# Multi-query attention, then six windowed-attention transformer layers with gated feed-forward and normalisation

A Trainium2 kernel in raw Bass, and a series of changes to it. Each change is traced through the code, then its result is given.

The kernel runs four stages: constants, multi-query attention, `DEPTH` = 6 layers of windowed attention with a gated feed-forward, and an output normalisation. In `mqa_stage` the tensor engine writes score tiles alternately into two PSUM banks, DVE takes `row_max`, and the negated maximum re-enters the transposed scores through two extra query columns. The scalar engine then writes exponentials to `probs`, and the tensor engine multiplies these by `va`, whose column of ones also gives their sums. In `layers_stage` each engine walks its own list of tokens once per cycle, and the feed-forward exchanges PSUM ring slots between the tensor engine and its readers. Most order between engines comes from `Events`, where `at(k, cycle)` is `per` credits, `per` increments for each earlier cycle, and k more.

## The inputs

The reference program's inputs, by name, type and shape:

~~~text
L0_attn_x: float32 [8, 512, 128]
L0_attn_Wq: float32 [128, 128]
L0_attn_bq: float32 [128]
L0_attn_Wk: float32 [128, 8]
L0_attn_bk: float32 [8]
L0_attn_Wv: float32 [128, 8]
L0_attn_bv: float32 [8]
L0_attn_Wo: float32 [128, 128]
L0_attn_bo: float32 [128]
L0_ffn_Wqkv: float32 [6, 128, 3072]
L0_ffn_q_scale: float32 [6, 64]
L0_ffn_k_scale: float32 [6, 64]
L0_ffn_Wo: float32 [6, 1024, 128]
L0_ffn_ln_g: float32 [6, 128]
L0_ffn_ln_b: float32 [6, 128]
L0_ffn_W1: float32 [6, 128, 682]
L0_ffn_b1: float32 [6, 682]
L0_ffn_W2: float32 [6, 341, 128]
L0_ffn_b2: float32 [6, 128]
~~~

## The kernel

This version passes the check below. Parts that the changes do not touch are left out, as marked.

~~~python
from contextlib import ExitStack
import numpy as np
import concourse.bass as bass
from concourse.bass import OrderedEngineSet
from concourse import mybir
from concourse.alu_op_type import AluOpType as ALU
ACT = mybir.ActivationFunctionType
AX = mybir.AxisListType
F32 = mybir.dt.float32
F32R = mybir.dt.float32r
BF16 = mybir.dt.bfloat16
P = 128
B, S, D = 8, 512, 128
TILES = S // P
MQA_H, MQA_D = 16, 8
DEPTH, H, DH = 6, 16, 64
INNER = H * DH
WINDOW = 32
FF = int(D * 4 * 2 / 3)
FC = -(-FF // P)
FR = FF - (FC - 1) * P
BIAS_ROW = 96
QK_SCALE = 8.0
MASKED = -1e30
LOWEST = -3e38
LN_EPS = 1e-5
L2_EPS2 = 1e-24
class Events:
    def __init__(self, semaphore, per):
        self.sem, self.per = semaphore, per
    def at(self, k, cycle):
        return cycle * self.per + (self.per + k)
def rotary_tables():
# ... lines 34 to 44 left out
def constants_stage(nc, c, x_in, credits, arrived):
    with ExitStack() as ctx:
        zeroed = ctx.enter_context(nc.semaphore("zeroed"))
        selected = ctx.enter_context(nc.semaphore("selected"))
        loaded = ctx.enter_context(nc.semaphore("loaded"))
        spread = ctx.enter_context(nc.semaphore("spread"))
        block = ctx.enter_context(nc.Block())
        @block.sync
        def _(sp):
            for b in range(B):
                sp.dma_start(c["x_tok"][:, b * TILES:(b + 1) * TILES, :],
                             x_in[b].rearrange("(t p) d -> p t d", p=P)).then_inc(loaded, 16)
            for e in credits:
                sp.sem_inc(e.sem, e.per)
            sp.wait_ge(selected, 9)
            for n in range(1, P // WINDOW):
                rows = slice(n * WINDOW, (n + 1) * WINDOW)
                for mask in ("mask_win", "mask_first"):
                    sp.dma_start(c[mask][rows, :], c["mask_win"][0:WINDOW, :]).then_inc(spread, 16)
            sp.wait_ge(loaded, 16 * B)
            sp.wait_ge(spread, 16 * 2 * (P // WINDOW - 1))
        @block.vector
        def _(dve):
            nc.vector.memset(arrived["w1"][:, :, :], 0.0)
            nc.vector.memset(arrived["w2"][:, FC - 1, :], 0.0)
            nc.vector.memset(arrived["b1"][:, :, :], 0.0)
            nc.vector.memset(c["ones"][:, :], 1.0)
            nc.vector.memset(c["mean_of"][:, :], 1.0 / D)
            nc.vector.memset(c["minus_half"][:, :], -0.5)
            nc.vector.memset(c["least"][:, 0, :], L2_EPS2 / (QK_SCALE * QK_SCALE))
            nc.vector.memset(c["least"][:, 1, :], L2_EPS2)
            nc.vector.memset(c["ident"][:, :], 0.0)
            nc.vector.memset(c["ident_bf"][:, :], 0.0)
            nc.vector.memset(c["mask_qk"][:, :], 0.0)
            nc.vector.memset(c["mask_kq"][:, :], 0.0)
            nc.vector.memset(c["mask_win"][0:WINDOW, :], 0.0)
            nc.vector.memset(c["mask_first"][0:WINDOW, :], 0.0).then_inc(zeroed, 1)
        @block.gpsimd
        def _(pool):
            pool.wait_ge(zeroed, 1)
            step = [0]
            def select(out, pattern, compare, base, fill, channel):
                nc.gpsimd.affine_select(out=out, in_=out, compare_op=compare, fill=fill, base=base,
                                        pattern=pattern, channel_multiplier=channel).then_inc(selected, 1)
                step[0] += 1
                pool.wait_ge(selected, step[0])
            select(c["ident"][:, :], [[-1, P]], ALU.not_equal, 0, 1.0, 1)
            select(c["ident_bf"][:, :], [[-1, P]], ALU.not_equal, 0, 1.0, 1)
            select(c["mask_qk"][:, :], [[-1, P]], ALU.is_ge, 0, MASKED, 1)
            select(c["mask_kq"][:, :], [[1, P]], ALU.is_ge, 0, MASKED, -1)
            for mask in ("mask_win", "mask_first"):
                own = c[mask][0:WINDOW, :].rearrange("p (h k) -> p h k", k=2 * WINDOW)
                select(own, [[0, 8], [1, 2 * WINDOW]], ALU.is_ge, 0, MASKED, -1)
                select(own, [[0, 8], [-1, 2 * WINDOW]], ALU.is_ge, WINDOW, MASKED, 1)
            select(c["mask_first"][0:WINDOW, :].rearrange("p (h k) -> p h k", k=2 * WINDOW),
                   [[0, 8], [1, 2 * WINDOW]], ALU.is_ge, -WINDOW, MASKED, 0)
SLOTS = 32
AHEAD = 5
GROUPS = MQA_H * SLOTS // P
PER_GROUP = MQA_H // GROUPS
QKV_W = D + 2 * MQA_D
SCORE_SCALE = float(np.float32(1.0) / np.sqrt(np.float32(MQA_D)))
PROB_AT = {0: 0, 1: 512, 3: 896, 2: 1024}
PROB_BANKS = ((0,), (1, 3), (2,))
PROBS_W = 1280
def mqa_events(sem):
    return {
        **{f"{name}{k}": Events(sem(f"a_{name}{k}"), n) for name, n in (("stats", 2), ("var", 1), ("rstd", 1))
           for k in range(3)},
        "v": Events(sem("a_v"), 1),
        "xn": Events(sem("a_xn"), 1), "xnT_full": Events(sem("a_xnT_full"), 1), "xnT": Events(sem("a_xnT"), 1),
        "qkv_full": Events(sem("a_qkv_full"), 2), "hi": Events(sem("a_hi"), 2), "lo": Events(sem("a_lo"), 2),
        "t1_full": Events(sem("a_t1_full"), 5), "t1": Events(sem("a_t1"), 5),
        "s_full": Events(sem("a_s_full"), MQA_H * TILES), "s_max": Events(sem("a_s_max"), MQA_H * TILES),
        "m_hi": Events(sem("a_m_hi"), GROUPS), "m": Events(sem("a_m"), GROUPS),
        "t2_full": Events(sem("a_t2_full"), GROUPS), "t2": Events(sem("a_t2"), GROUPS),
        "st_full": Events(sem("a_st_full"), 3 * MQA_H), "exp": Events(sem("a_exp"), 3 * MQA_H),
        "pv_full": Events(sem("a_pv_full"), GROUPS), "pv": Events(sem("a_pv"), GROUPS),
        "k1": Events(sem("a_k1"), 1),
        "pvT_full": Events(sem("a_pvT_full"), GROUPS), "recip": Events(sem("a_recip"), GROUPS),
        "attn": Events(sem("a_attn"), GROUPS),
        "oT_full": Events(sem("a_oT_full"), 1), "oT": Events(sem("a_oT"), 1), "proj": Events(sem("a_proj"), 1),
        "o": Events(sem("a_o"), 1), "x2": Events(sem("a_x2"), 1), "y": Events(sem("a_y"), 1),
        "yT_full": Events(sem("a_yT_full"), 1), "yT": Events(sem("a_yT"), 1),
    }
def mqa_stage(nc, c, e, weights, residual, first_layer):
    with ExitStack() as ctx:
        def sb(name, shape, dt=F32):
            return ctx.enter_context(nc.sbuf_tensor(name, shape, dt))
        def bank(name):
            return ctx.enter_context(nc.psum_tensor(name, [P, 512], F32))
# ... lines 136 to 146 left out
        kT = sb("a_kT", [P, PER_GROUP, S], F32R)
        kT1 = sb("a_kT1", [P, PER_GROUP, S], F32R)
        v_next = sb("a_v_next", [P, TILES, MQA_D])
        row_max = sb("a_row_max", [P, TILES, MQA_H])
        probs = sb("a_probs", [P, 2, PER_GROUP, PROBS_W])
        pv = sb("a_pvb", [P, S])
        recip = sb("a_recipb", [P, GROUPS, TILES, PER_GROUP])
        attn, attnT = sb("a_attnb", [P, TILES, D]), sb("a_attnTb", [P, S])
        o, y = sb("a_ob", [P, TILES, D]), sb("a_yb", [P, TILES, D])
        carrier = sb("a_carrier", [P, 1])
        turn = [bank("a_turn0"), bank("a_turn1")]
        score = [bank("a_score0"), bank("a_score1")]
        scoreT = [bank("a_scoreT0"), bank("a_scoreT1"), bank("a_scoreT2")]
        pv_bank = bank("a_pv_bank")
        w_loaded = ctx.enter_context(nc.semaphore("a_w_loaded"))
        padded = ctx.enter_context(nc.semaphore("a_padded"))
        stored = ctx.enter_context(nc.semaphore("a_stored"))
        block = ctx.enter_context(nc.Block())
        ident, ident_bf, ones = c["ident"], c["ident_bf"], c["ones"]
        x_tok, xT = c["x_tok"], c["xT"]
        pvT = turn[1][:, :].rearrange("p (t h s) -> p t h s", t=TILES, h=PER_GROUP)
        def each(eng, sequence, next_sequence=lambda: None):
            sequence(0, first=True)
            next_sequence()
            with eng.Fori(1, B - 1) as b:
                sequence(b)
            next_sequence()
            sequence(B - 1, last=True)
        @block.sync
        def _(sp):
            at = 0
            for w, b_, n in (("Wq", "bq", D), ("Wk", "bk", MQA_D), ("Wv", "bv", MQA_D)):
                sp.dma_start(wqkv[:, at:at + n], weights[w]).then_inc(w_loaded, 16)
                sp.dma_start(bqkv[:, at:at + n], weights[b_].rearrange("(a n) -> a n", a=1)).then_inc(w_loaded, 16)
                at += n
            sp.dma_start(wo[:, :], weights["Wo"]).then_inc(w_loaded, 16)
            sp.dma_start(bo[:, :], weights["bo"].rearrange("(a n) -> a n", a=1)).then_inc(w_loaded, 16)
            sp.wait_ge(w_loaded, 16 * 8)
            first_layer(sp)
            with sp.Fori(0, B) as b:
                sp.wait_ge(w_loaded, 16 * 8)
                sp.wait_ge(e["x2"].sem, e["x2"].at(1, b))
                sp.dma_start(residual[:, bass.ds(b * TILES, TILES), :], x_tok[:, bass.ds(b * TILES, TILES), :])\
                    .then_inc(stored, 16)
            sp.wait_ge(stored, 16 * B)
        @block.gpsimd
        def _(pool):
            nc.gpsimd.memset(va[:, :, :], 0.0)
            nc.gpsimd.memset(qa[:, :, :, :].bitcast(F32), 0.0)
            nc.gpsimd.memset(kT[:, :, :].bitcast(F32), 0.0)
            nc.gpsimd.memset(ka[:, :, :, :].bitcast(F32), 0.0).then_inc(padded, 1)
            pool.wait_ge(padded, 1)
            nc.gpsimd.memset(ka[:, :, :, 24:26].bitcast(F32), 1.0)
            nc.gpsimd.memset(va[:, :, MQA_D:MQA_D + 1], 1.0).then_inc(padded, 1)
            def inverse_deviation(norm, b):
                pool.wait_ge(e[f"var{norm}"].sem, e[f"var{norm}"].at(1, b))
                nc.gpsimd.tensor_tensor(rstd[:, norm, :], var[:, norm, :], c["minus_half"][:, 0:TILES],
                                        ALU.pow).then_inc(e[f"rstd{norm}"].sem, 1)
            def keys_again(b):
                pool.wait_ge(e["t1"].sem, e["t1"].at(1, b))
                pool.wait_ge(e["st_full"].sem, e["st_full"].at(0, b))
                blocks = lambda keys: keys[:, :, :].rearrange("p i (t n) -> p (i t) n", n=P)
                nc.gpsimd.tensor_tensor(blocks(kT1), blocks(kT).bitcast(F32),
                                        ones[:, :].unsqueeze(1).broadcast_to([P, PER_GROUP * TILES, P]),
                                        ALU.mult).then_inc(e["k1"].sem, 1)
            def sequence(b, first=False, last=False):
                if not first:
                    inverse_deviation(1, b - 1)
                    inverse_deviation(2, b - 1)
                if not last:
                    inverse_deviation(0, b + 1)
                    keys_again(b + 1)
            inverse_deviation(0, 0)
            keys_again(0)
            each(pool, sequence)
            inverse_deviation(1, B - 1)
            inverse_deviation(2, B - 1)
        @block.tensor
        def _(pe):
            pe.wait_ge(w_loaded, 16 * 8)
            pe.wait_ge(padded, 2)
            def scores(b, g, i, qt):
                s = (g * PER_GROUP + i) * TILES + qt
                n = P * (qt + 1)
                out = score[s % 2]
                pe.wait_ge(e["s_max"].sem, e["s_max"].at(s - 1, b))
                nc.tensor.matmul(out[:, 0:n], qT0[:, g, qt * P:(qt + 1) * P], kT[:, i, 0:n], start=True, stop=False)
                nc.tensor.matmul(out[:, n - P:n], ident_bf[:, :], c["mask_qk"][:, :],
                                 start=False, stop=True).then_inc(e["s_full"].sem, 1)
            def scoresT(b, g, i, n_bank):
                h = g * PER_GROUP + i
                pe.wait_ge(e["exp"].sem, e["exp"].at(3 * h + n_bank - 2, b))
                at = 0
                for kt in PROB_BANKS[n_bank]:
                    n = S - kt * P
                    out = scoreT[n_bank]
                    nc.tensor.matmul(out[:, at:at + n], kT1[:, i, kt * P:(kt + 1) * P], qT1[:, g, kt * P:S],
                                     start=True, stop=False)
                    last = nc.tensor.matmul(out[:, at:at + P], ident_bf[:, :], c["mask_kq"][:, :],
                                            start=False, stop=True)
                    at += n
                last.then_inc(e["st_full"].sem, 1)
            def weighted_values(b, g, kt):
                if kt == 0:
                    pe.wait_ge(e["exp"].sem, e["exp"].at(3 * PER_GROUP * (g + 1), b))
                    pe.wait_ge(e["pv"].sem, e["pv"].at(g, b))
                    if g == 0:
                        pe.wait_ge(e["v"].sem, e["v"].at(1, b))
                for i in range(PER_GROUP):
                    last = nc.tensor.matmul(pv_bank[32 * i:32 * i + 32, kt * P:S], va[:, kt, :],
                                            probs[:, g % 2, i, PROB_AT[kt]:PROB_AT[kt] + S - kt * P],
                                            start=(kt == 0), stop=(kt == TILES - 1))
                if kt == TILES - 1:
                    last.then_inc(e["pv_full"].sem, 1)
            def turn_with_max(b, g):
                pe.wait_ge(e["m"].sem, e["m"].at(g + 1, b))
                turned(b, 0, stacked(g), "t2_full", ("t2", g + 1, 0))
            def head(b, shifted=None, for_max=None, weighted=None, between=None):
                for what, k in (("T", 0), ("S", 0), ("T", 1), ("S", 1), ("T", 2), ("S", 2), ("V", 0), ("S", 3)):
                    if what == "T" and shifted:
# ... lines 267 to 324 left out
            def turn_y(b, ahead):
                pe.wait_ge(e["y"].sem, e["y"].at(1, b + ahead))
                turned(b, 0, [y[:, t, :] for t in range(TILES)], "yT_full", ("yT", 1, ahead))
            def sequence(b, first=False, last=False):
                pe.wait_ge(e["k1"].sem, e["k1"].at(1, b))
                pe.wait_ge(e["t1"].sem, e["t1"].at(5, b))
                for g in range(GROUPS):
                    pe.wait_ge(e["t2"].sem, e["t2"].at(g + 1, b))
                    for i in range(PER_GROUP):
                        h = g * PER_GROUP + i
                        then = h + AHEAD
                        head(b, shifted=(g, i), weighted=(g - 1, (i,)) if g else None,
                             for_max=(b, then // PER_GROUP, then % PER_GROUP) if then < MQA_H else None,
                             between=(lambda: turn_with_max(b, g + 1)) if i == 3 and g + 1 < GROUPS else None)
                        if g >= 2 and i == 0:
                            turn_values(b, g - 2)
                        if (g, i) == (1, 1) and not first:
                            turn_y(b, -1)
                        if last:
                            continue
                        if (g, i) == (2, 2):
                            turn_xn(b)
                        elif g == 3 and i < 2:
                            project(b, i)
                        elif (g, i) == (3, 2):
                            turn_keys(b)
                        elif (g, i) == (3, 3):
                            turn_queries(b, 0)
                if last:
                    turn_values(b, GROUPS - 2)
                    head(b, weighted=(GROUPS - 1, range(TILES)))
                    turn_values(b, GROUPS - 1)
                    turn_attn(b)
                    project_out(b)
                    turn_y(b, 0)
                    return
                pe.wait_ge(e["t1"].sem, e["t1"].at(2, b + 1))
                head(b, for_max=(b + 1, 0, 0), weighted=(GROUPS - 1, (0, 1)))
                turn_values(b, GROUPS - 2)
                head(b, for_max=(b + 1, 0, 1), weighted=(GROUPS - 1, (2, 3)), between=lambda: turn_queries(b, 1))
                head(b, for_max=(b + 1, 0, 2), between=lambda: turn_queries(b, 2))
                turn_values(b, GROUPS - 1)
                head(b, for_max=(b + 1, 0, 3))
                turn_attn(b)
                turn_queries(b, 3)
                project_out(b)
                head(b, for_max=(b + 1, 1, 0), between=lambda: turn_first(b))
# ... lines 372 to 387 left out
        def _(act):
# ... lines 389 to 391 left out
            def exps(b, g, i):
                h = g * PER_GROUP + i
                for n_bank, (at, n) in enumerate(((0, 512), (512, 512), (1024, 256))):
# ... lines 395 to 397 left out
                    nc.scalar.activation(probs[:, g % 2, i, at:at + n], scoreT[n_bank][:, 0:n], ACT.Exp,
                                         scale=SCORE_SCALE).then_inc(e["exp"].sem, 1)
            def turned_input(b):
                act.wait_ge(e["xnT_full"].sem, e["xnT_full"].at(1, b + 1))
# ... lines 402 to 419 left out
            def queries_turned(b, g):
                act.wait_ge(e["t1_full"].sem, e["t1_full"].at(g + 2, b + 1))
                copy(qT0[:, g, :], turn[0][:, :]).then_inc(e["t1"].sem, 1)
            def values_next(b):
                copy(va[:, :, 0:MQA_D], v_next[:, :, :]).then_inc(e["v"].sem, 1)
# ... lines 425 to 434 left out
            def turned_with_max(b, g):
                act.wait_ge(e["t2_full"].sem, e["t2_full"].at(g + 1, b))
                copy(qT1[:, g, :], turn[0][:, :]).then_inc(e["t2"].sem, 1)
            def sequence(b, first=False, last=False):
                for g in range(GROUPS):
                    for i in range(PER_GROUP):
                        exps(b, g, i)
                        if i == 3 and g + 1 < GROUPS:
                            turned_with_max(b, g + 1)
                        if g >= 1 and i == 3:
                            values_group(b, g - 1)
                        if (g, i) == (1, 1) and not first:
                            output_turned(b - 1)
                        if last:
                            continue
                        if (g, i) == (2, 2):
                            turned_input(b)
                        elif g == 3 and i < 2:
                            hi_parts(b, i)
                        elif (g, i) == (3, 2):
                            keys_turned(b)
                        elif (g, i) == (3, 3):
                            queries_turned(b, 0)
                if last:
                    values_group(b, GROUPS - 1)
                    attn_turned(b)
                    output_turned(b)
                    return
                queries_turned(b, 1)
                values_group(b, GROUPS - 1)
                values_next(b)
                queries_turned(b, 2)
                attn_turned(b)
                queries_turned(b, 3)
                turned_with_max(b + 1, 0)
# ... lines 470 to 479 left out
        def _(dve):
            dve.wait_ge(padded, 2)
            def mean_and_var(b, norm, tiles, after=None):
                stats = e[f"stats{norm}"]
                dve.wait_ge(padded, 2)
# ... lines 485 to 495 left out
                nc.vector.tensor_scalar(var[:, norm, :], stat[:, norm, :, 1], LN_EPS, None,
                                        ALU.add).then_inc(e[f"var{norm}"].sem, 1)
            def normalised(b, norm, out, tiles):
                dve.wait_ge(e[f"rstd{norm}"].sem, e[f"rstd{norm}"].at(1, b))
# ... lines 500 to 503 left out
            def weighted(b, g):
# ... lines 505 to 508 left out
                nc.vector.tensor_tensor(
                    attn[:, :, g * width:(g + 1) * width].rearrange("p t (h d) -> p t h d", d=MQA_D),
                    pvT[:, :, :, 0:MQA_D], recip[:, g, :, :].unsqueeze(3).broadcast_to([P, TILES, PER_GROUP, MQA_D]),
                    ALU.mult).then_inc(e["attn"].sem, 1)
            def lo_parts(b, u):
                dve.wait_ge(e["hi"].sem, e["hi"].at(u + 1, b + 1))
# ... lines 515 to 518 left out
                nc.vector.tensor_tensor(qa[:, two, :, 8:16], q, qa[:, two, :, 0:8].bitcast(F32), ALU.subtract)
                nc.vector.memset(qa[:, two, :, 24:26].bitcast(F32), 0.0)
                nc.vector.tensor_tensor(ka[:, two, :, 16:24], k, ka[:, two, :, 0:8].bitcast(F32),
                                        ALU.subtract).then_inc(e["lo"].sem, 1)
            def maxima(b, g, i):
                for qt in range(TILES):
                    h = g * PER_GROUP + i
                    s = h * TILES + qt
                    dve.wait_ge(e["s_full"].sem, e["s_full"].at(s + 1, b))
                    nc.vector.tensor_reduce(row_max[:, qt, h:h + 1], score[s % 2][:, 0:P * (qt + 1)], AX.X,
                                            ALU.max).then_inc(e["s_max"].sem, 1)
            def negated_maxima(b, g):
                heads = slice(g * PER_GROUP, (g + 1) * PER_GROUP)
                dve.wait_ge(e["s_max"].sem, e["s_max"].at((g + 1) * PER_GROUP * TILES, b))
                dve.wait_ge(e["t1_full"].sem, e["t1_full"].at(g + 2, b))
                nc.vector.tensor_scalar(qa[:, :, heads, 24], row_max[:, :, heads], -1.0, None,
                                        ALU.mult).then_inc(e["m_hi"].sem, 1)
                dve.wait_ge(e["m_hi"].sem, e["m_hi"].at(g + 1, b))
                nc.vector.scalar_tensor_tensor(out=qa[:, :, heads, 25], in0=row_max[:, :, heads], scalar=-1.0,
                                               in1=qa[:, :, heads, 24].bitcast(F32), op0=ALU.mult,
                                               op1=ALU.subtract).then_inc(e["m"].sem, 1)
# ... lines 540 to 542 left out
            def add_output(b):
                dve.wait_ge(e["o"].sem, e["o"].at(1, b))
                four = x_tok[:, bass.ds(b * TILES, TILES), :]
                nc.vector.tensor_tensor(four, four, o[:, :, :], ALU.add).then_inc(e["x2"].sem, 1)
            def sequence(b, first=False, last=False):
                for g in range(GROUPS):
                    for i in range(PER_GROUP):
                        then = g * PER_GROUP + i + AHEAD
                        if then < MQA_H:
                            maxima(b, then // PER_GROUP, then % PER_GROUP)
                        if i == 2 and g + 1 < GROUPS:
                            negated_maxima(b, g + 1)
                        if g >= 2 and i == 1:
                            weighted(b, g - 2)
                        if not first:
                            if (g, i) == (0, 0):
                                mean_and_var(b - 1, 1, projected, "proj")
                            elif (g, i) == (0, 1):
                                normalised(b - 1, 1, o, projected).then_inc(e["o"].sem, 1)
                            elif (g, i) == (0, 2):
                                add_output(b - 1)
                            elif (g, i) == (0, 3):
                                mean_and_var(b - 1, 2, tiles_of(b - 1), "x2")
                            elif (g, i) == (1, 0):
                                normalised(b - 1, 2, y, tiles_of(b - 1)).then_inc(e["y"].sem, 1)
                        if last:
                            continue
                        if (g, i) == (1, 3):
                            mean_and_var(b + 1, 0, tiles_of(b + 1))
                        elif (g, i) == (2, 0):
                            normalised(b + 1, 0, xn, tiles_of(b + 1)).then_inc(e["xn"].sem, 1)
                        elif g == 3 and i < 2:
                            lo_parts(b, i)
                if last:
                    weighted(b, GROUPS - 2)
                    weighted(b, GROUPS - 1)
                    mean_and_var(b, 1, projected, "proj")
                    normalised(b, 1, o, projected).then_inc(e["o"].sem, 1)
                    add_output(b)
                    mean_and_var(b, 2, tiles_of(b), "x2")
                    normalised(b, 2, y, tiles_of(b)).then_inc(e["y"].sem, 1)
                    return
                for i in range(PER_GROUP):
                    maxima(b + 1, 0, i)
                    if i == 0:
                        weighted(b, GROUPS - 2)
                    elif i == 2:
                        weighted(b, GROUPS - 1)
                negated_maxima(b + 1, 0)
                maxima(b + 1, 1, 0)
# ... lines 593 to 601 left out
QKV = 3 * INNER
PAIRS = H // 2
HALF = PAIRS // 2
KEYS = 2 * WINDOW
WINDOWS = P // WINDOW
VW = DH + 1
LOADS = 9 + 2 * FC + 2
PART = {"q": 0, "k": 1, "v": 2}
CYCLE = {
# ... lines 611 to 621 left out
FFN = ("XF", "mean", "XC", "FSQ", "var", "FV", "FP", "DG", "spread", "XM", "XH", "XL", "GG", "GEL", "AA", "A01", "A2",
       "A2m", "F4", "XN")
RINGS = {"Tq": 1, "Tk": 1, "X": 1, "V": 1, "O": 1, "W": 1, "mean": 1, "var": 1, "spread": 1, "GG": 2, "AA": 1, "A2": 1,
         "F4": 1}
AFTER = {"Act": {"Qq:3": ("NQ", 0), "Qk:3": ("NQ", 1), "EV:3": ("NQ", 2)},
# ... lines 627 to 639 left out
SLOT = slots()
def in_cycle(name, t):
    return next(at for _, n, at in tokens("PE") if n == name and (at - t) % TILES == 0)
# ... lines 643 to 667 left out
def layer_events(sem):
    each = lambda *names: {n: Events(sem(n), TILES) for n in names}
    once = lambda *names: {n: Events(sem(n), 1) for n in names}
    return {
        "xs_hi": Events(sem("xs_hi"), 2), "xs": Events(sem("xs"), 2),
        **each(*(f"{w}_{n}" for w in "qk" for n in ("proj", "square", "rotated", "sums", "floor", "norm", "added", "ready",
                                                    "T_full", "T"))),
        **each("v_proj", "v"), **{f"v_moved{m}": Events(sem(f"v_moved{m}"), 160) for m in range(TILES)},
        **each("s_full", "row_max", "shifted", "exp", "pT_full", "pT"),
        "pv_full": Events(sem("pv_full"), 2 * TILES), "recip": Events(sem("recip"), 2 * TILES),
        "attn": Events(sem("attn"), 2 * TILES),
        **each("oT_full", "oT", "w_full", "x_mid"),
        **once("xf", "mean_full", "centred", "f_square", "var_full", "f_var", "f_rstd", "diag", "spread_full", "xn", "xn_hi",
               "xn_lo", "y_full", "x_new"),
        "gate_full": Events(sem("gate_full"), 2), "gelu": Events(sem("gelu"), FC),
        "up_full": Events(sem("up_full"), 2), "gated": Events(sem("gated"), FC),
    }
# ... lines 685 to 710 left out
def layers_stage(nc, c, e, w, arrived):
    with ExitStack() as ctx:
        def sb(name, shape, dt=F32):
            return ctx.enter_context(nc.sbuf_tensor(name, shape, dt))
        def banks(name):
            return ctx.enter_context(nc.psum_tensor(name, [P, 2 * 512], F32))
        def sem(name):
            return ctx.enter_context(nc.semaphore(name))
# ... lines 719 to 757 left out
        def wait_seq(eng, name, cyc, k=1):
            eng.wait_ge(e[name].sem, e[name].at(k - e[name].per, cyc))
        def wait_moved(eng, t, cyc):
            moved = e[f"v_moved{t % TILES}"]
            eng.wait_ge(moved.sem, moved.at(160 + (t // TILES) * 160, cyc))
        def run(eng, name, step, next_cycle=lambda: None, new_layer=lambda layer: None):
            def cycle(kind, cyc, b, new=None):
                for s_, t, token in steps_of(name, kind):
                    step(s_, t, token, cyc, b, new)
# ... lines 767 to 779 left out
            cycle("tail", DEPTH * B, 0)
        def all_loaded(new):
            return new * (16 * LOADS) + 16 * LOADS
        def previous(b):
# ... lines 784 to 789 left out
        def _(sp):
            def step(s_, t, token, cyc, b, new):
                kind = s_[0]
                if kind == "VM":
# ... lines 794 to 820 left out
        def _(pool):
# ... lines 822 to 826 left out
            nc.gpsimd.memset(v[:, 1, :, :, :], 1.0)
            nc.gpsimd.memset(hidden[:, FC - 1, :], 0.0).then_inc(padded, 1)
            pool.wait_ge(padded, 1)
            nc.gpsimd.memset(hidden[BIAS_ROW:BIAS_ROW + 1, FC - 1, :], 1.0).then_inc(padded, 1)
            def step(s_, t, token, cyc, b, new):
                kind = s_[0]
                w_, j = kind[-1], "qk".find(kind[-1])
                if kind in ("Nq", "Nk"):
                    wait_tile(pool, f"{w_}_floor", t, cyc)
                    nc.gpsimd.tensor_tensor(norms[:, t % 2, j, :], sums[:, t % 2, j, :], c["minus_half"][:, 0:H],
                                            ALU.pow).then_inc(e[f"{w_}_norm"].sem, 1)
                elif kind in ("Aq", "Ak"):
                    wait_tile(pool, f"{w_}_rotated", t, cyc)
                    nc.gpsimd.tensor_tensor(by_cos[:, j, :], by_cos[:, j, :], by_sin[:, j, :],
                                            ALU.add).then_inc(e[f"{w_}_added"].sem, 1)
                elif kind in ("Mq", "Mk"):
                    wait_tile(pool, f"{w_}_norm", t, cyc)
                    wait_tile(pool, f"{w_}_added", t, cyc)
                    heads = by_cos[:, j, :].rearrange("p (h d) -> p h d", d=DH)
                    nc.gpsimd.tensor_tensor(heads, heads, norms[:, t % 2, j, :].unsqueeze(2).broadcast_to([P, H, DH]),
                                            ALU.mult).then_inc(e[f"{w_}_ready"].sem, 1)
                elif kind == "FP":
                    wait_seq(pool, "f_var", cyc)
                    nc.gpsimd.tensor_tensor(f_rstd[:, :], f_var[:, :], c["minus_half"][:, 0:TILES],
                                            ALU.pow).then_inc(e["f_rstd"].sem, 1)
                elif kind == "NF":
                    pool.wait_ge(loaded, all_loaded(new))
                    wait_seq(pool, "y_full", cyc)
                    nc.gpsimd.tensor_tensor(w2[:, :, :], in_w2[:, :, :], ones[:, :].unsqueeze(1).broadcast_to([P, FC, D]),
                                            ALU.mult).then_inc(p_used, 1)
            run(pool, "Pool", step)
        @block.tensor
        def _(pe):
            pe.wait_ge(padded, 2)
            user = {}
            def take(slot, cyc, name, offset):
                if slot in user:
                    last, at = user[slot]
                    pe.wait_ge(e[last].sem, e[last].at(at, cyc))
                user[slot] = (name, offset)
                return ring[slot]
            def next_cycle():
                for slot, (name, at) in user.items():
                    user[slot] = (name, at - e[name].per)
            def hi_lo(out, stationary, moving, parts):
                for n, (a, b_) in enumerate(parts):
                    last = nc.tensor.matmul(out, stationary[a], moving[b_], start=(n == 0), stop=(n == 2))
                return last
            def step(s_, t, token, cyc, b, new):
                kind = s_[0]
                w_ = kind[-1]
                if kind in ("Pq", "Pk", "Pv"):
# ... lines 879 to 885 left out
                    if new is not None and t == TILES:
                        pe.wait_ge(p_lo, new * 3 + part + 1)
                    tile = slice((t % TILES) * P, (t % TILES + 1) * P)
                    for half in range(2):
# ... lines 890 to 902 left out
                elif kind == "S":
# ... lines 904 to 909 left out
                    for i in range(PAIRS):
                        for n in range(WINDOWS):
                            queries = slice(n * WINDOW, (n + 1) * WINDOW)
                            keys = slice((t % TILES) * P + n * WINDOW, (t % TILES) * P + n * WINDOW + KEYS)
                            for a in range(2):
                                rows = slice(a * DH, (a + 1) * DH)
                                at = a * 512 + i * KEYS
                                last = nc.tensor.matmul(score[queries, at:at + KEYS], qT[rows, t % 2, i, queries],
                                                        kT[rows, i, keys], start=False, stop=True, skip_group_check=True)
                    last.then_inc(e["s_full"].sem, 1)
                elif kind == "X":
                    wait_tile(pe, "exp", t, cyc)
                    out = take(SLOT[token], cyc, "pT", tile_at("pT", t, 1))
                    for i in range(PAIRS):
# ... lines 924 to 956 left out
                elif kind == "NO":
                    pe.wait_ge(wo_loaded, new * 16 + 16)
                elif kind == "NF":
                    pe.wait_ge(loaded, all_loaded(new))
                    slot = SLOT["F4"]
                    if slot in user:
# ... lines 963 to 968 left out
                    last.then_inc(p_bias_full, 1)
                    pe.wait_ge(p_bias, new + 1)
                else:
                    ffn(kind, token, cyc)
            def ffn(kind, token, cyc):
                slot = SLOT[token]
                if kind == "mean":
                    wait_seq(pe, "xf", cyc)
                    out = take(slot, cyc, "centred", 0)
                    nc.tensor.matmul(out[:, 0:S], c["mean_of"][:, :], xf[:, :], start=True,
                                     stop=True).then_inc(e["mean_full"].sem, 1)
                elif kind == "var":
                    wait_seq(pe, "f_square", cyc)
# ... lines 982 to 986 left out
                elif kind == "spread":
                    wait_seq(pe, "diag", cyc)
                    out = take(slot, cyc, "xn", 0)
                    nc.tensor.matmul(out[:, 0:S], ones[:, :], diag[:, :, :].rearrange("p t n -> p (t n)"), start=True,
                                     stop=True).then_inc(e["spread_full"].sem, 1)
                elif kind == "GG":
                    wait_seq(pe, "xn_lo", cyc)
# ... lines 994 to 1099 left out
        def _(dve):
            dve.wait_ge(padded, 2)
            dve.wait_ge(tables_loaded, 16 * 4)
            def step(s_, t, token, cyc, b, new):
# ... lines 1104 to 1171 left out
                elif kind == "NQ":
                    k = s_[1]
                    dve.wait_ge(p_hi, new * 3 + k + 1)
                    cols = slice(k * INNER, (k + 1) * INNER)
                    nc.vector.tensor_tensor(qkv_lo[:, cols], in_qkv[:, cols], qkv_hi[:, cols].bitcast(F32),
# ... lines 1177 to 1183 left out
                elif kind == "NF":
                    dve.wait_ge(p_bias_full, new + 1)
                    nc.vector.tensor_scalar(in_w1[:, :, :], in_w1[:, :, :], in_g[:, 0:1], None, ALU.mult)\
                        .then_inc(p_scaled, 1)
                    nc.vector.tensor_tensor(b1[:, :], ring[SLOT["F4"]][:, 0:2 * FC],
                                            in_b1[:, :, :].rearrange("p a j -> p (a j)"), ALU.add).then_inc(p_bias, 1)
                elif kind == "NL":
                    dve.wait_ge(p_w1_hi, new + 1)
                    nc.vector.tensor_tensor(w1_lo[:, :, :], in_w1[:, :, :], w1_hi[:, :, :].bitcast(F32),
                                            ALU.subtract).then_inc(p_used, 1)
                else:
                    ffn(kind, cyc, b)
            def ffn(kind, cyc, b):
# ... lines 1197 to 1211 left out
                elif kind == "DG":
                    wait_seq(dve, "f_rstd", cyc)
                    nc.vector.tensor_tensor(diag[:, :, :], ident[:, :].unsqueeze(1).broadcast_to([P, TILES, P]),
                                            f_rstd[:, :].unsqueeze(2).broadcast_to([P, TILES, P]), ALU.mult)\
                        .then_inc(e["diag"].sem, 1)
                elif kind == "XM":
                    wait_seq(dve, "spread_full", cyc)
# ... lines 1219 to 1233 left out
                elif kind == "XN":
                    wait_seq(dve, "y_full", cyc)
                    x = rows(0, P, S)
                    nc.vector.tensor_tensor(x, ring_of("F4")[:, 0:S], x, ALU.add).then_inc(e["x_new"].sem, 1)
            run(dve, "DVE", step)
def output_stage(nc, c, residual, out_dram):
    with ExitStack() as ctx:
        def sb(name, shape, dt=F32):
            return ctx.enter_context(nc.sbuf_tensor(name, shape, dt))
        def sem(name):
            return ctx.enter_context(nc.semaphore(name))
# ... lines 1245 to 1247 left out
        turn = [ctx.enter_context(nc.psum_tensor(f"o_turn{b}", [P, S], F32)) for b in range(B)]
# ... lines 1249 to 1252 left out
        def _(pe):
            for b in range(B):
                for t in range(TILES):
                    last = nc.tensor.transpose(turn[b][:, t * P:(t + 1) * P], c["xT"][:, b, t * P:(t + 1) * P],
                                               c["ident"][:, :])
                last.then_inc(turned, 1)
        @block.gpsimd
        def _(pool):
            pool.wait_ge(x_loaded, 16)
            for b in range(B + 1):
                if b < B:
                    pool.wait_ge(var_done, b + 1)
                    nc.gpsimd.tensor_tensor(rstd[:, b, :], var[:, b, :], c["minus_half"][:, 0:TILES],
                                            ALU.pow).then_inc(rstd_done, 1)
                if b >= 1:
                    pool.wait_ge(normalised, b)
                    four = x[:, (b - 1) * TILES:b * TILES, :]
                    nc.gpsimd.tensor_tensor(four, four, o[:, (b - 1) % 2, :, :], ALU.add).then_inc(summed, 1)
        @block.vector
        def _(dve):
            for b in range(B + 1):
                if b < B:
# ... lines 1275 to 1282 left out
                    dve.wait_ge(stats, 2 * b + 2)
                    nc.vector.tensor_scalar(var[:, b, :], stat[:, b, :, 1], LN_EPS, None, ALU.add).then_inc(var_done, 1)
                if b >= 1:
                    dve.wait_ge(rstd_done, b)
# ... lines 1287 to 1294 left out
        def _(sp):
            sp.dma_start(x[:, :, :], residual).then_inc(x_loaded, 16)
            for b in range(B):
                sp.wait_ge(summed, b + 1)
                sp.dma_start(out_dram[b].rearrange("(t p) d -> p t d", p=P),
                             x[:, b * TILES:(b + 1) * TILES, :]).then_inc(stored, 16)
            sp.wait_ge(stored, 16 * B)
def program(nc, a, out_dram):
    with ExitStack() as ctx:
        def sb(name, shape, dt=F32):
            return ctx.enter_context(nc.sbuf_tensor(name, shape, dt))
        def sem(name):
            return ctx.enter_context(nc.semaphore(name))
        c = {
            "xT": sb("xT", [P, B, S]),
            "ident": sb("ident", [P, P]), "ident_bf": sb("ident_bf", [P, P], BF16),
            "ones": sb("ones", [P, P]), "mean_of": sb("mean_of", [P, P]), "minus_half": sb("minus_half", [P, H]), "least": sb("least", [P, 2, H]),
            "mask_qk": sb("mask_qk", [P, P], BF16), "mask_kq": sb("mask_kq", [P, P], BF16),
            "mask_win": sb("mask_win", [P, 512], BF16), "mask_first": sb("mask_first", [P, 512], BF16),
        }
        mqa, layers = mqa_events(sem), layer_events(sem)
        arrived = arriving(sb, sem)
        ffn_inputs = {n: a["L0_ffn_" + n] for n in FFN_INPUTS}
        def first_layer(sp):
            for k in range(4):
                sp.dma_start(arrived["tables"][:, k, :, :], a["tables"][k].rearrange("(t p) d -> p t d", p=P))\
                    .then_inc(arrived["tables_loaded"], 16)
            load_layer(sp, arrived, ffn_inputs, 0)
        residual = nc.dram_tensor("residual", (P, B * TILES, D), F32, kind="Internal").ap()
        with nc.sbuf_tensor("x_tok", [P, B * TILES, D], F32) as x_tok:
# ... lines 1325 to 1330 left out
FFN_INPUTS = ("Wqkv", "q_scale", "k_scale", "Wo", "ln_g", "ln_b", "W1", "b1", "W2", "b2")
def kernel(**inputs):
# ... lines 1333 to 1337 left out
    args = {n: nc.dram_tensor(n, a.shape, mybir.dt.from_np(a.dtype), kind="ExternalInput").ap()
            for n, a in arrays.items()}
    out = nc.dram_tensor("out", (B, S, D), F32, kind="ExternalOutput").ap()
# ... lines 1341 to 1343 left out
~~~

## The check

Each version is built for the chip and then run in the instruction-level simulator with its race detector on. The run must end, and the outputs must be finite and agree with the reference within bounds. A version can fail by a data race (a PSUM bank conflict among them), a semaphore race, a deadlock, NaN or inf, wrong values, a read of memory that it has not written, or a refusal by the build. The simulator fills memory that was never written with NaN and refuses most reads of bytes that still belong to an earlier tile.

## Change 1, to the kernel above

~~~diff
--- before.py
+++ after.py
@@ -230,9 +230,8 @@
                 n = P * (qt + 1)
                 out = score[s % 2]
                 pe.wait_ge(e["s_max"].sem, e["s_max"].at(s - 1, b))
-                nc.tensor.matmul(out[:, 0:n], qT0[:, g, qt * P:(qt + 1) * P], kT[:, i, 0:n], start=True, stop=False)
-                nc.tensor.matmul(out[:, n - P:n], ident_bf[:, :], c["mask_qk"][:, :],
-                                 start=False, stop=True).then_inc(e["s_full"].sem, 1)
+                nc.tensor.matmul(out[:, 0:n], qT0[:, g, qt * P:(qt + 1) * P], kT[:, i, 0:n], start=True,
+                                 stop=True).then_inc(e["s_full"].sem, 1)
             def scoresT(b, g, i, n_bank):
                 h = g * PER_GROUP + i
                 pe.wait_ge(e["exp"].sem, e["exp"].at(3 * h + n_bank - 2, b))
~~~

The change drops the matmul that added `mask_qk` to the diagonal block of `score`, so one matmul now writes each score tile and increments `s_full`. Two things are to be checked: whether a `row_max` taken over unmasked columns still yields the reference softmax once `probs` is normalised, and whether `s_full` still counts one increment per tile, after the last write that `tensor_reduce` reads.

`maxima` reduces `score[s % 2][:, 0:P * (qt + 1)]`, so each query's maximum now also covers the later keys of its 128-wide diagonal block and cannot fall below the causal maximum. `negated_maxima` stores its negative in `qa` columns 24 and 25 against the 1.0 in `ka[:, :, :, 24:26]`, which subtracts one constant per query. `scoresT` still adds `mask_kq`, so later keys exponentiate to 0 and the others have exponents of at most 0, up to rounding. The constant scales the values and the sum from the ones column of `va` alike, and the multiply by `recip` cancels it. With `SCORE_SCALE` 0.354, fp32 underflow needs a gap near 247, or 31 per product in an eight-term dot product of projected normalised rows. The softmax stands.

`s_full` has 16 * 4 = 64 counts per cycle, and `scores` still increments once per s. The sole matmul, `start=True`, overwrites columns 0:n, exactly what tile s reads. It waits for `at(s - 1, b)`, so tile s - 2 has left that bank. Count and order hold.

Verdict: it passes the check.

Result: the version passed the check.

## Change 2, on top of change 1

~~~diff
--- before.py
+++ after.py
@@ -21,6 +21,7 @@
 FR = FF - (FC - 1) * P
 BIAS_ROW = 96
 QK_SCALE = 8.0
+LOWEST = float(np.finfo(np.float32).min)
 MASKED = -1e30
 LOWEST = -3e38
 LN_EPS = 1e-5
@@ -56,7 +57,7 @@
                              x_in[b].rearrange("(t p) d -> p t d", p=P)).then_inc(loaded, 16)
             for e in credits:
                 sp.sem_inc(e.sem, e.per)
-            sp.wait_ge(selected, 9)
+            sp.wait_ge(selected, 8)
             for n in range(1, P // WINDOW):
                 rows = slice(n * WINDOW, (n + 1) * WINDOW)
                 for mask in ("mask_win", "mask_first"):
@@ -76,7 +77,6 @@
             nc.vector.memset(c["ident"][:, :], 0.0)
             nc.vector.memset(c["ident_bf"][:, :], 0.0)
             nc.vector.memset(c["mask_qk"][:, :], 0.0)
-            nc.vector.memset(c["mask_kq"][:, :], 0.0)
             nc.vector.memset(c["mask_win"][0:WINDOW, :], 0.0)
             nc.vector.memset(c["mask_first"][0:WINDOW, :], 0.0).then_inc(zeroed, 1)
         @block.gpsimd
@@ -90,8 +90,7 @@
                 pool.wait_ge(selected, step[0])
             select(c["ident"][:, :], [[-1, P]], ALU.not_equal, 0, 1.0, 1)
             select(c["ident_bf"][:, :], [[-1, P]], ALU.not_equal, 0, 1.0, 1)
-            select(c["mask_qk"][:, :], [[-1, P]], ALU.is_ge, 0, MASKED, 1)
-            select(c["mask_kq"][:, :], [[1, P]], ALU.is_ge, 0, MASKED, -1)
+            select(c["mask_qk"][:, S - P:S], [[-1, P]], ALU.is_ge, 0, MASKED, 1)
             for mask in ("mask_win", "mask_first"):
                 own = c[mask][0:WINDOW, :].rearrange("p (h k) -> p h k", k=2 * WINDOW)
                 select(own, [[0, 8], [1, 2 * WINDOW]], ALU.is_ge, 0, MASKED, -1)
@@ -119,6 +118,7 @@
         "m_hi": Events(sem("a_m_hi"), GROUPS), "m": Events(sem("a_m"), GROUPS),
         "t2_full": Events(sem("a_t2_full"), GROUPS), "t2": Events(sem("a_t2"), GROUPS),
         "st_full": Events(sem("a_st_full"), 3 * MQA_H), "exp": Events(sem("a_exp"), 3 * MQA_H),
+        "causal": Events(sem("a_causal"), TILES * GROUPS),
         "pv_full": Events(sem("a_pv_full"), GROUPS), "pv": Events(sem("a_pv"), GROUPS),
         "k1": Events(sem("a_k1"), 1),
         "pvT_full": Events(sem("a_pvT_full"), GROUPS), "recip": Events(sem("a_recip"), GROUPS),
@@ -153,7 +153,7 @@
         recip = sb("a_recipb", [P, GROUPS, TILES, PER_GROUP])
         attn, attnT = sb("a_attnb", [P, TILES, D]), sb("a_attnTb", [P, S])
         o, y = sb("a_ob", [P, TILES, D]), sb("a_yb", [P, TILES, D])
-        carrier = sb("a_carrier", [P, 1])
+        carrier, unused = sb("a_carrier", [P, 1]), sb("a_unused", [P, S], BF16)
         turn = [bank("a_turn0"), bank("a_turn1")]
         score = [bank("a_score0"), bank("a_score1")]
         scoreT = [bank("a_scoreT0"), bank("a_scoreT1"), bank("a_scoreT2")]
@@ -209,13 +209,26 @@
                 nc.gpsimd.tensor_tensor(blocks(kT1), blocks(kT).bitcast(F32),
                                         ones[:, :].unsqueeze(1).broadcast_to([P, PER_GROUP * TILES, P]),
                                         ALU.mult).then_inc(e["k1"].sem, 1)
+            def causal(b, g):
+                pool.wait_ge(e["exp"].sem, e["exp"].at(3 * PER_GROUP * (g + 1), b))
+                for kt in range(TILES):
+                    own = probs[:, g % 2, :, PROB_AT[kt]:PROB_AT[kt] + P]
+                    nc.gpsimd.affine_select(out=own, in_=own, compare_op=ALU.is_ge, fill=0.0, base=0,
+                                            pattern=[[0, PER_GROUP], [1, P]], channel_multiplier=-1)\
+                        .then_inc(e["causal"].sem, 1)
             def sequence(b, first=False, last=False):
                 if not first:
                     inverse_deviation(1, b - 1)
+                causal(b, 0)
+                if not first:
                     inverse_deviation(2, b - 1)
+                causal(b, 1)
                 if not last:
                     inverse_deviation(0, b + 1)
+                causal(b, 2)
+                if not last:
                     keys_again(b + 1)
+                causal(b, 3)
             inverse_deviation(0, 0)
             keys_again(0)
             each(pool, sequence)
@@ -239,15 +252,13 @@
                 for kt in PROB_BANKS[n_bank]:
                     n = S - kt * P
                     out = scoreT[n_bank]
-                    nc.tensor.matmul(out[:, at:at + n], kT1[:, i, kt * P:(kt + 1) * P], qT1[:, g, kt * P:S],
-                                     start=True, stop=False)
-                    last = nc.tensor.matmul(out[:, at:at + P], ident_bf[:, :], c["mask_kq"][:, :],
-                                            start=False, stop=True)
+                    last = nc.tensor.matmul(out[:, at:at + n], kT1[:, i, kt * P:(kt + 1) * P], qT1[:, g, kt * P:S],
+                                            start=True, stop=True)
                     at += n
                 last.then_inc(e["st_full"].sem, 1)
             def weighted_values(b, g, kt):
+                pe.wait_ge(e["causal"].sem, e["causal"].at(TILES * g + kt + 1, b))
                 if kt == 0:
-                    pe.wait_ge(e["exp"].sem, e["exp"].at(3 * PER_GROUP * (g + 1), b))
                     pe.wait_ge(e["pv"].sem, e["pv"].at(g, b))
                     if g == 0:
                         pe.wait_ge(e["v"].sem, e["v"].at(1, b))
@@ -524,8 +535,10 @@
                     h = g * PER_GROUP + i
                     s = h * TILES + qt
                     dve.wait_ge(e["s_full"].sem, e["s_full"].at(s + 1, b))
-                    nc.vector.tensor_reduce(row_max[:, qt, h:h + 1], score[s % 2][:, 0:P * (qt + 1)], AX.X,
-                                            ALU.max).then_inc(e["s_max"].sem, 1)
+                    n = P * (qt + 1)
+                    nc.vector.tensor_tensor_reduce(unused[:, 0:n], score[s % 2][:, 0:n], c["mask_qk"][:, S - n:S], 1.0,
+                                                   LOWEST, ALU.add, ALU.max, accum_out=row_max[:, qt, h:h + 1])\
+                        .then_inc(e["s_max"].sem, 1)
             def negated_maxima(b, g):
                 heads = slice(g * PER_GROUP, (g + 1) * PER_GROUP)
                 dve.wait_ge(e["s_max"].sem, e["s_max"].at((g + 1) * PER_GROUP * TILES, b))
@@ -1308,7 +1321,7 @@
             "xT": sb("xT", [P, B, S]),
             "ident": sb("ident", [P, P]), "ident_bf": sb("ident_bf", [P, P], BF16),
             "ones": sb("ones", [P, P]), "mean_of": sb("mean_of", [P, P]), "minus_half": sb("minus_half", [P, H]), "least": sb("least", [P, 2, H]),
-            "mask_qk": sb("mask_qk", [P, P], BF16), "mask_kq": sb("mask_kq", [P, P], BF16),
+            "mask_qk": sb("mask_qk", [P, S], BF16),
             "mask_win": sb("mask_win", [P, 512], BF16), "mask_first": sb("mask_first", [P, 512], BF16),
         }
         mqa, layers = mqa_events(sem), layer_events(sem)
~~~

The change puts causal masking of the maxima into `tensor_tensor_reduce` with a widened `mask_qk`, and of `probs` into `affine_select` calls in `causal`. Two things are to be checked: whether successive writes of `a_unused` are ordered against each other, and whether the pool's order of `causal`, `inverse_deviation` and `keys_again` lets `weighted_values` proceed and read only selected blocks.

Every call in `maxima` writes `unused[:, 0:n]` from column 0 with n between 128 and 512, so tiles s and s + 1 overlap in at least 128 columns. Before tile s + 1, DVE waits for `s_full` at s + 2. That count comes from a score matmul that waited for `e["s_max"].at(s, b)`, which covers tiles 0 to s - 1 and not s. Queue order does not fill the gap: the Trainium skill's VectorE page calls the flush between instructions a start-to-start gap, not a data-visibility fence. The two writes of `a_unused` are therefore unordered, which is a data race. All uses of the buffer are outputs in this diff, so no `row_max` is computed from it; the race lies in the buffer alone.

`causal(b, g)` waits for 12 * (g + 1) counts of `exp` and posts four, and `weighted_values` waits for 4g + kt + 1. `keys_again(b + 1)` precedes `causal(b, 3)`, but needs only the turned keys and 48 `st_full`, both issued before the tensor engine reaches group 3's values. That order closes no circle.

Verdict: it fails with a data race.

Result: the version failed with a data race.

~~~text
RaceCondition: Single-core race (core 0)
WRITE(a_unused) without proper synchronization with prior op WRITE(a_unused) which is DVE instruction #34, but this WRITE is only synchronized with DVE instructions through #33.
Prior Instruction I-2699 : DVE TENSOR_TENSOR_REDUCE_ADD_MAX wait:S[a_s_full]>=65 out=[dt.bfloat16@a_unused_set:[[512, 128], [1, 128]], dt.float32@a_row_max_set:[[64, 128], [1, 1]]] in=[dt.float32@a_score0_set:[[512, 128], [1, 128]], dt.bfloat16@mask_qk_set+384:[[512, 128], [1, 128]], -300000000000000000000000000000000000000, 1] isa_opcode=174 verify=True op_name=TENSOR_TENSOR_REDUCE_ADD_MAX rd1_en=True subdim=0 shape=CustomDveShape.TTSS imm2=0.0 row=1 perf_max=0 stateful=False 
[cut]
~~~

## Change 3, to the kernel above

~~~diff
--- before.py
+++ after.py
@@ -849,20 +849,28 @@
                     wait_seq(pool, "f_var", cyc)
                     nc.gpsimd.tensor_tensor(f_rstd[:, :], f_var[:, :], c["minus_half"][:, 0:TILES],
                                             ALU.pow).then_inc(e["f_rstd"].sem, 1)
+                elif kind == "DG":
+                    wait_seq(pool, "f_rstd", cyc)
+                    nc.gpsimd.tensor_tensor(diag[:, :, :], ident[:, :].unsqueeze(1).broadcast_to([P, TILES, P]),
+                                            f_rstd[:, :].unsqueeze(2).broadcast_to([P, TILES, P]), ALU.mult)\
+                        .then_inc(e["diag"].sem, 1)
                 elif kind == "NF":
                     pool.wait_ge(loaded, all_loaded(new))
-                    wait_seq(pool, "y_full", cyc)
+                    wait_seq(pool, "y_full", cyc, 0)
                     nc.gpsimd.tensor_tensor(w2[:, :, :], in_w2[:, :, :], ones[:, :].unsqueeze(1).broadcast_to([P, FC, D]),
                                             ALU.mult).then_inc(p_used, 1)
             run(pool, "Pool", step)
         @block.tensor
         def _(pe):
             pe.wait_ge(padded, 2)
-            user = {}
-            def take(slot, cyc, name, offset):
+            user, biased = {}, set()
+            def take(slot, cyc, name, offset, new=None):
                 if slot in user:
                     last, at = user[slot]
                     pe.wait_ge(e[last].sem, e[last].at(at, cyc))
+                if slot in biased and new is not None:
+                    pe.wait_ge(p_bias, new + 1)
+                    biased.discard(slot)
                 user[slot] = (name, offset)
                 return ring[slot]
             def next_cycle():
~~~

The change adds a `DG` branch to the pool's `step`, lowers the `y_full` count awaited in its `NF` branch by one, and gives `take` a `biased` set and a `new` argument. Two things are to be checked: whether `diag` is written and its semaphore incremented exactly once per cycle, and whether every matmul reading the old `w2` has finished before `NF` overwrites it.

`diag` is a `once` event, one count per cycle, and the DVE branch `elif kind == "DG"` still stands to feed `wait_seq(pe, "diag", cyc)`. The diff edits no table that assigns tokens to engines, so `DG` stays where it was served. In `take`, nothing added puts a slot into `biased`, so the new test is never true. Neither part changes the order.

`wait_seq` awaits `at(k - per, cyc)`, and with `per` = 1 that is cyc + 1 + k - 1 = cyc + k. DVE's `XN` uses k = 1 before it reads `ring_of("F4")`, so cyc + 1 marks the end of this cycle's second feed-forward product. The version above waits for the same count in `NF`, letting that product finish with the old weights. With k = 0 the pool is released at cyc, the count left by the cycle before. Its other wait, `loaded`, counts the DMAs that load a layer and says nothing of this cycle's matmuls. This cycle's matmuls may still be reading `w2` on the tensor engine when the pool's `tensor_tensor` writes `w2[:, :, :]`. No wait in `NF` separates the two: a data race on `w2`, able to mix two layers' weights.

Verdict: it fails with a data race.

Result: the version failed with a data race.

~~~text
RaceCondition: Single-core race (core 0)
WRITE(w2) without proper synchronization with prior op READ(w2) which is PE instruction #10334, but this WRITE is only synchronized with PE instructions through #10333.
Prior Instruction I-8732 :  PE Matmult wait:S[x_mid]>=R[PE_tmp_8018] out=[dt.float32@ring0_set:[[1024, 128], [1, 512]]] in=[dt.float32@hidden_set:[[1536, 128], [1, 512]], dt.float32@w2_set:[[384, 128], [1, 128]]] start_tensor_calc=True stop_tensor_calc=False tile_size=(128, 128) tile_position=(0, 0) 
Current Instruction I-4772 :  PL TensorTensor wait:S[y_full]>=R[Pool_tmp_4626] out=[dt.float32@w2_set:[[384, 128], [1, 384]]] in=[dt.float32@in_w2_set:[[384, 128], [1, 384]], dt.float32@ones_set:[[128, 128], [0, 3], [1, 128]]] op=AluOpType.mult  update:S[p_used]++1
~~~
